# A change to a kernel

A Trainium2 kernel in raw Bass. Each change is traced through the code before it is run; then its result is given, and at the end why.

## The inputs

From the reference program:

~~~python
kernel_name = 'mk_prb_d1_jaxref_r8_a0e742'
~~~

The reference program's inputs, by name, type and shape:

~~~text
L0_attn_X: float32 [8, 256, 128]
L0_attn_W_q: float32 [128, 128]
L0_attn_W_k: float32 [128, 128]
L0_attn_W_v: float32 [128, 128]
L0_attn_b_q: float32 [128]
L0_attn_b_k: float32 [128]
L0_attn_b_v: float32 [128]
L0_ffn_Wqkv: float32 [6, 128, 3072]
L0_ffn_q_scale: float32 [6, 64]
L0_ffn_k_scale: float32 [6, 64]
L0_ffn_Wo: float32 [6, 1024, 128]
L0_ffn_ln_g: float32 [6, 128]
L0_ffn_ln_b: float32 [6, 128]
L0_ffn_W1: float32 [6, 128, 682]
L0_ffn_b1: float32 [6, 682]
L0_ffn_W2: float32 [6, 341, 128]
L0_ffn_b2: float32 [6, 128]
~~~

## The kernel

This version passes the check below. Parts that the changes do not touch are left out, as marked.

~~~python
from contextlib import ExitStack
import concourse.bass as bass
import numpy as np
from concourse import mybir
F32 = mybir.dt.float32
F32R = mybir.dt.float32r
BF16 = mybir.dt.bfloat16
ALU = mybir.AluOpType
ACT = mybir.ActivationFunctionType
AX = mybir.AxisListType
P = 128
SEQS, LEN = 8, 256
TILES = LEN // P
DEPTH, HEADS, DH, WIN = 6, 16, 64, 32
INNER = HEADS * DH
HD = DH // 2
PAIRS = HEADS // 2
HID = int(P * 4 * 2 / 3)
HCH = 3
HLAST = HID - 2 * P
STEPS = DEPTH * SEQS
CH = 512
CHH = CH // DH
QKV = 3 * INNER
WLOADS = 6
WCH = QKV // CH
MASKED = -1.0e30
DEEP = 4
QK_BANK, V_BANK = (2, 0, 1, 2, 0, 2, 0, 2), (1, 0, 1, 1)
EPS = 1e-5
def nth(per, n, e):
    return max(0, n * per + e)
def live(n):
    return 0 <= n < STEPS
def program(nc, X, Wq, Wk, Wv, bq, bk, bv, Wqkv, q_scale, k_scale, Wo, ln_g, ln_b, W1, b1, W2, b2,
            rot_base, masks, ident_f, out):
    ctx = ExitStack()
    with ctx:
        def sb(name, cols, dt=F32):
            return ctx.enter_context(nc.sbuf_tensor(name, [P, cols], dt))
        def sem(name):
            return ctx.enter_context(nc.semaphore(name))
        def sems(name, k):
            return [sem(f"{name}{i}") for i in range(k)]
        ident = sb("ident", P)
        identh = sb("identh", P, BF16)
        mask = sb("mask", 4 * 64, BF16)
        maskf = sb("maskf", 4 * 64)
        x_tok = sb("x_tok", SEQS * TILES * P)
        acc = sb("acc", SEQS * TILES * P)
        w_new = sb("w_new", QKV)
        w_hi = sb("w_hi", QKV, F32R)
        w_lo = sb("w_lo", QKV, F32R)
        w_o = sb("w_o", 2 * PAIRS * P)
        w_1 = sb("w_1", 2 * 2 * HID)
        w_2 = sb("w_2", 2 * HCH * P)
        b_1 = sb("b_1", 2 * HCH * DEPTH)
        gain = sb("gain", DEPTH)
        shift = sb("shift", DEPTH)
        rbase = sb("rbase", 4 * TILES * DH)
        scales = sb("scales", 2 * DEPTH * DH)
        rtab = sb("rtab", DEPTH * 4 * TILES * DH)
        xin = sb("xin", 2 * TILES * P)
        xs = sb("xs", 2 * TILES * P)
        x_hi = sb("x_hi", 2 * LEN, F32R)
        x_lo = sb("x_lo", 2 * LEN, F32R)
        sq = sb("sq", 2 * CH)
        t1 = sb("t1", 2 * CH)
        t2 = sb("t2", 2 * CH)
        rot = sb("rot", TILES * 4 * CH)
        n2 = sb("n2", TILES * 2 * HEADS)
        n2c = sb("n2c", TILES * 2 * HEADS)
# ... lines 73 to 79 left out
        eps = sb("eps", TILES)
        qt = sb("qt", PAIRS * LEN)
        kt = sb("kt", PAIRS * (WIN + LEN))
        v = sb("v", TILES * INNER)
        vb = sb("vb", TILES * INNER)
        es = sb("es", 2 * CH)
        m8 = sb("m8", 2 * PAIRS)
        s8 = sb("s8", 2 * PAIRS)
        r8 = sb("r8", 2 * PAIRS)
        pz = sb("pz", 2 * PAIRS * P)
        ot = sb("ot", PAIRS * LEN)
        stat = sb("stat", TILES * 6)
        mv = sb("mv", TILES * 2)
# ... lines 93 to 95 left out
        xg = sb("xg", LEN)
        gt = sb("gt", HCH * LEN)
        ht = sb("ht", HCH * LEN)
        place = 0
        def early(cols):
            nonlocal place
            place += cols
            return rot[:, place - cols:place]
        aw = early(3 * P)
        abv = early(P)
        axin = early(LEN)
        ax = early(LEN)
        aq = early(LEN)
        ak = early(LEN)
        av = early(2 * LEN)
        aprob = early(TILES * LEN)
        apt = early(TILES * LEN)
        abq = sb("abq", 2)
        st0 = sb("st0", SEQS * TILES * 6)
        mv0 = sb("mv0", SEQS * TILES * 2)
        ve0 = sb("ve0", SEQS * TILES)
        rs0 = sb("rs0", SEQS * TILES)
        am2 = sb("am2", TILES)
        as2 = sb("as2", TILES)
        ar2 = sb("ar2", TILES)
        bank = [ctx.enter_context(nc.psum_tensor(f"bank{i}", [P, CH], F32)) for i in range(8)]
        pQ = bank[0:3]
        pT, pS, pP, pO, pF = bank[3:8]
        s_const = sem("s_const")
        s_x = sem("s_x")
        s_wq = sem("s_wq")
        s_wh = sems("s_wh", WCH)
        s_wl = sems("s_wl", WCH)
        s_w = sem("s_w")
        s_zero = sem("s_zero")
        s_rbase = sem("s_rbase")
        s_x0 = sem("s_x0")
        s_xready = sem("s_xready")
        s_xin = sems("s_xin", 2)
        s_xt = sem("s_xt")
        s_xh = sem("s_xh")
        s_xl = sem("s_xl")
        s_qk = sem("s_qk")
        s_vp = sems("s_vp", 4)
        s_sq = sem("s_sq")
        s_rot = sem("s_rot")
# ... lines 142 to 148 left out
        s_rn = sem("s_rn")
        s_sc = sems("s_sc", 8)
        s_qt = sems("s_qt", 8)
        s_qte = sems("s_qte", 8)
        s_v = sems("s_v", 4)
        s_vb = sems("s_vb", TILES)
        s_s = sem("s_s")
        s_max = sem("s_max")
# ... lines 157 to 184 left out
        s_out = sem("s_out")
        def layer(n):
            return n // SEQS
        def par(n):
            return (n // SEQS) % 2
        def tokens(t, n, T, k=1):
            o = (n % SEQS) * (TILES * P) + T * P
            return t[:, o:o + k * P]
        def buffer(t, n, w):
            return t[:, (n % 2) * w:(n % 2 + 1) * w]
        def width(j):
            return P if j < HCH - 1 else HLAST
        def heads(a):
            return a.rearrange("p (h c) -> p h c", c=DH)
        def table(n, kind, T):
            off = layer(n) * (4 * TILES * DH) + (kind * TILES + T) * DH
            return rtab[:, off:off + DH]
        def over(a, k, w):
            return a.unsqueeze(2).to_broadcast([P, k, w])
        qt3 = qt[:, :].rearrange("p (a t) -> p a t", a=PAIRS)
        kt3 = kt[:, :].rearrange("p (a t) -> p a t", a=PAIRS)
        pz4 = pz[:, :].rearrange("p (b s c) -> p b s c", b=2, s=2)
        pz5 = pz[:, :].rearrange("p (b s h q) -> p b s h q", b=2, s=2, h=HEADS)
        ot6 = ot[:, :].rearrange("p (a t s l q) -> p a t s l q", a=PAIRS, t=TILES, s=2, l=2)
        def some(s):
            return 0 <= s < SEQS
        block = ctx.enter_context(nc.Block())
        @block.sync
        def _(sp):
            sp.dma_start(acc[:, :].rearrange("p (s t c) -> p s t c", s=SEQS, t=TILES),
                         X.rearrange("s (t p) c -> p s t c", p=P)).then_inc(s_x, 16)
            for dst, src in ((ident[:, :], ident_f), (maskf[:, :], masks),
                             (rbase[:, :], rot_base),
                             (aw[:, 0:P], Wq), (aw[:, P:2 * P], Wk), (aw[:, 2 * P:3 * P], Wv),
                             (abq[:, 0:1], bq.rearrange("(p a) -> p a", a=1)),
                             (abq[:, 1:2], bk.rearrange("(p a) -> p a", a=1)),
                             (abv[:, :], bv.partition_broadcast(P)),
                             (scales[:, 0:DEPTH * DH], q_scale.rearrange("l c -> (l c)").partition_broadcast(P)),
                             (scales[:, DEPTH * DH:], k_scale.rearrange("l c -> (l c)").partition_broadcast(P)),
                             ):
                sp.dma_start(dst, src).then_inc(s_const, 16)
            for dst, src in ((gain, ln_g), (shift, ln_b)):
                sp.dma_start(dst[:, :], src.rearrange("l c -> c l"), allow_slow_non_contiguous=True)\
                  .then_inc(s_const, 16)
            def weights(l):
                p = l % 2
                sp.wait_ge(s_w, max(0, l - 1) * 16 * WLOADS)
                sp.dma_start(w_o[:, p * PAIRS * P:(p + 1) * PAIRS * P].rearrange("p (a c) -> p a c", a=PAIRS),
                             Wo[l * INNER:(l + 1) * INNER, :].rearrange("(a p) c -> p a c", p=P)).then_inc(s_w, 16)
                sp.dma_start(w_1[:, p * 2 * HID:(p + 1) * 2 * HID], W1[l * P:(l + 1) * P, :]).then_inc(s_w, 16)
                for j in range(HCH):
                    rows = width(j)
                    o = (p * HCH + j) * P
                    sp.dma_start(w_2[0:rows, o:o + P], W2[l * HID + j * P:l * HID + j * P + rows, :])\
                      .then_inc(s_w, 16)
                o = (p * HCH + HCH - 1) * P
                sp.dma_start(w_2[HLAST:HLAST + 1, o:o + P], b2[l:l + 1, :]).then_inc(s_w, 16)
            def qkv_weights(l):
                for c in range(WCH):
                    sp.wait_ge(s_wl[c], l)
                sp.dma_start(w_new[:, :], Wqkv[l * P:(l + 1) * P, :]).then_inc(s_wq, 16)
            qkv_weights(0)
            for half in range(2):
                for j in range(HCH):
                    o, c = (half * HCH + j) * DEPTH, half * HID + j * P
                    sp.dma_start(b_1[0:width(j), o:o + DEPTH], b1[:, c:c + width(j)].rearrange("l c -> c l"),
                                 allow_slow_non_contiguous=True).then_inc(s_const, 16)
            weights(0)
            weights(1)
            qkv_weights(1)
            def shifted(n, dst, signal):
                src = tokens(x_tok, n, 0, TILES).rearrange("p (t c) -> p t c", t=TILES)
                dst = buffer(dst, n, LEN).rearrange("p (t c) -> p t c", t=TILES)
                h = P // 2
                sp.dma_start(dst[16:P, :, h:], src[15:P - 1, :, h:]).then_inc(signal, 16)
                sp.dma_start(dst[1:16, :, h:], src[0:15, :, h:]).then_inc(signal, 16)
                sp.dma_start(dst[0:1, 1, h:], src[P - 1:P, 0, h:]).then_inc(signal, 16)
                sp.dma_start(dst[:, :, 0:h], src[:, :, 0:h]).then_inc(signal, 16)
            def load_x(n):
                if n < SEQS:
                    sp.wait_ge(s_x0, n + 1)
                else:
                    sp.wait_ge(s_xready, n - SEQS + 1)
                sp.wait_ge(s_xt, nth(1, n, -1))
                shifted(n, xin, s_xin[n % 2])
            def load_xs(n):
                sp.wait_ge(s_mid, nth(TILES, n, TILES))
                sp.wait_ge(s_xn, nth(1, n, -1))
                shifted(n, xs, s_xs[n % 2])
            def copy_v0(n):
                for c in range(2):
                    sp.wait_ge(s_v[c], n + 1)
                sp.wait_ge(s_av, nth(4, n - 1, 2))
                sp.dma_start(vb[WIN:P, 0:INNER], v[0:P - WIN, 0:INNER]).then_inc(s_vb[0], 16)
            def copy_v1(n):
                for c in range(4):
                    sp.wait_ge(s_v[c], n + 1)
                sp.wait_ge(s_av, nth(4, n - 1, 4))
                sp.dma_start(vb[0:WIN, INNER:], v[P - WIN:P, 0:INNER]).then_inc(s_vb[1], 16)
                sp.dma_start(vb[WIN:P, INNER:], v[0:P - WIN, INNER:]).then_inc(s_vb[1], 16)
            def later_weights(n):
                if n % SEQS == 0 and 0 < n // SEQS < DEPTH - 1:
                    l = n // SEQS + 1
                    sp.wait_ge(s_xready, n)
                    weights(l)
                    qkv_weights(l)
            sp.wait_ge(s_zero, 2)
            def iteration(n):
                if live(n - 5):
                    later_weights(n - 5)
                if live(n - 3):
                    copy_v1(n - 3)
                if live(n - 1):
                    load_x(n - 1)
                if live(n - 3):
                    copy_v0(n - 3)
                if live(n - 4):
                    load_xs(n - 4)
            for n in range(STEPS + DEEP):
                iteration(n)
            sp.wait_ge(s_fin, 1)
            sp.dma_start(out.rearrange("s (t p) c -> p s t c", p=P),
                         acc[:, :].rearrange("p (s t c) -> p s t c", s=SEQS, t=TILES)).then_inc(s_out, 16)
            sp.wait_ge(s_out, 16)
        NCONST = 19
        @block.gpsimd
        def _(pool):
            g = nc.gpsimd
# ... lines 313 to 318 left out
            g.memset(kt[:, :], 0.0).then_inc(s_zero, 1)
            pool.wait_ge(s_l0, 2 * SEQS * TILES)
            g.tensor_scalar(ve0[:, :].unsqueeze(2), mv0[:, :].rearrange("p (k a) -> p k a", a=2)[:, :, 1:2],
                            EPS, 1.0, ALU.add, ALU.mult).then_inc(s_l0p, 1)
            pool.wait_ge(s_l0p, 1)
            g.tensor_tensor(rs0[:, :], ve0[:, :], minus_half[:, 0:SEQS * TILES], ALU.pow).then_inc(s_l0p, 1)
            pool.wait_ge(s_const, 16 * NCONST)
            rt = rtab[:, :].rearrange("p (l k t c) -> p l k t c", l=DEPTH, k=4, t=TILES)
            rb = rbase[:, :].rearrange("p (k t c) -> p k t c", k=4, t=TILES)
            sc = scales[:, :].rearrange("p (z l c) -> p z l c", z=2, l=DEPTH)
            for z in range(2):
                for T in range(TILES):
                    g.tensor_tensor(rt[:, :, 2 * z, T, :], sc[:, z],
                                    rb[:, 2 * z, T, :].unsqueeze(1).to_broadcast([P, DEPTH, DH]), ALU.mult)
                    for h in range(2):
                        last = g.tensor_tensor(
                            rt[:, :, 2 * z + 1, T, h * HD:(h + 1) * HD], sc[:, z, :, (1 - h) * HD:(2 - h) * HD],
                            rb[:, 2 * z + 1, T, h * HD:(h + 1) * HD].unsqueeze(1).to_broadcast([P, DEPTH, HD]),
                            ALU.mult)
            last.then_inc(s_rbase, 1)
            def split_lo(l, c):
                pool.wait_ge(s_wh[c], l + 1)
                w = slice(c * CH, (c + 1) * CH)
                g.tensor_tensor(w_lo[:, w], w_new[:, w], w_hi[:, w].bitcast(F32), ALU.subtract).then_inc(s_wl[c], 1)
            def next_lo(n, c):
                if n % SEQS == SEQS - 1 and n < STEPS - 1:
                    split_lo(layer(n) + 1, c)
            def add(n, i):
                pool.wait_ge(s_rot, nth(8, n, i + 1))
                pool.wait_ge(s_qt[i], n)
                b = (i % 2) * CH
                g.tensor_tensor(rot[:, i * CH:(i + 1) * CH], t1[:, b:b + CH], t2[:, b:b + CH], ALU.add)\
                 .then_inc(s_add, 1)
            def scale(n, i):
                T, m = i // 4, i % 4
                pool.wait_ge(s_add, nth(8, n, i + 1))
                pool.wait_ge(s_rn, nth(TILES, n, T + 1))
                c = heads(rot[:, i * CH:(i + 1) * CH])
                r = rnorm[:, T * 2 * HEADS + m * CHH:T * 2 * HEADS + (m + 1) * CHH]
                g.tensor_tensor(c, c, over(r, CHH, DH), ALU.mult).then_inc(s_sc[i], 1)
            def divide(n, u):
                pool.wait_ge(s_rec, nth(4, n, u + 1))
                e = heads(es[:, (u % 2) * CH:(u % 2 + 1) * CH])
                g.tensor_tensor(e, e, over(r8[:, (u % 2) * PAIRS:(u % 2 + 1) * PAIRS], PAIRS, DH), ALU.mult)\
                 .then_inc(s_p, 1)
            def deviation(n):
                pool.wait_ge(s_mv, 2 * n + 2)
                g.tensor_tensor(ve[:, :].unsqueeze(2), mv[:, :].rearrange("p (k a) -> p k a", a=2)[:, :, 1:2],
                                eps[:, :].unsqueeze(2), ALU.add).then_inc(s_ve, 1)
                pool.wait_ge(s_ve, n + 1)
                g.tensor_tensor(rstd[:, :], ve[:, :], minus_half[:, 0:TILES], ALU.pow).then_inc(s_rstd, 1)
            def normalise(n):
                pool.wait_ge(s_rstd, n + 1)
                pool.wait_ge(s_xnt, n)
                x = buffer(xs, n, LEN)
                for T in range(TILES):
                    last = g.tensor_scalar(xn[:, T * P:(T + 1) * P], x[:, T * P:(T + 1) * P], mv[:, 2 * T:2 * T + 1],
                                           rstd[:, T:T + 1], ALU.subtract, ALU.mult)
                last.then_inc(s_xn, 1)
            for c in range(WCH):
                split_lo(0, c)
            def iteration(n):
                if live(n - 4):
                    deviation(n - 4)
                if live(n - 1):
                    add(n - 1, 3)
                if live(n - 2):
                    divide(n - 2, 0)
                if live(n - 4):
                    normalise(n - 4)
                if live(n - 1):
                    next_lo(n - 1, 0)
                    add(n - 1, 4)
                if live(n - 2):
                    next_lo(n - 2, 5)
                if live(n - 1):
                    scale(n - 1, 1)
                    next_lo(n - 1, 1)
                    scale(n - 1, 3)
                    scale(n - 1, 0)
                if live(n - 2):
                    divide(n - 2, 1)
                    next_lo(n - 2, 4)
                if live(n - 1):
                    scale(n - 1, 2)
                    next_lo(n - 1, 2)
                    add(n - 1, 5)
                    next_lo(n - 1, 3)
                    scale(n - 1, 4)
                    add(n - 1, 6)
                if live(n - 2):
                    divide(n - 2, 2)
                if live(n - 1):
                    scale(n - 1, 6)
                    scale(n - 1, 5)
                    add(n - 1, 7)
                if live(n - 2):
                    divide(n - 2, 3)
                if live(n - 1):
                    scale(n - 1, 7)
                if live(n):
                    add(n, 0)
                    add(n, 1)
                    add(n, 2)
            for n in range(STEPS + DEEP):
                iteration(n)
        @block.scalar
        def _(act):
# ... lines 427 to 429 left out
            def first_copy_p(s):
                act.wait_ge(s_a["pt"], nth(1, s, 1))
                act.wait_ge(s_a["o"], nth(1, s - 1, 1))
                a.activation(apt[:, :], pP[:, :], ACT.Copy).then_inc(s_a["pte"], 1)
            def first_copy_x(s):
                act.wait_ge(s_a["t"], nth(1, s, 1))
                act.wait_ge(s_a["qkv"], nth(3, s - 1, 3))
                a.activation(ax[:, :], pT[:, 0:LEN], ACT.Copy).then_inc(s_a["x"], 1)
            def first_bias(s):
                act.wait_ge(s_a["qkv"], nth(3, s, 1))
                act.wait_ge(s_a["s"], nth(1, s - 1, 1))
                a.activation(aq[:, :], pQ[0][:, 0:LEN], ACT.Identity, bias=abq[:, 0:1]).then_inc(s_a["q"], 1)
                act.wait_ge(s_a["qkv"], nth(3, s, 2))
                a.activation(ak[:, :], pQ[1][:, 0:LEN], ACT.Identity, bias=abq[:, 1:2]).then_inc(s_a["k"], 1)
            def first_exps(s):
                act.wait_ge(s_a["neg"], nth(1, s, 1))
                act.wait_ge(s_a["pt"], nth(1, s - 1, 1))
                act.wait_ge(s_a["rec"], nth(1, s - 1, 1))
                for T in range(TILES):
                    a.activation(aprob[:, T * LEN:(T + 1) * LEN], pS[:, T * LEN:(T + 1) * LEN], ACT.Exp,
                                 scale=float(P) ** -0.5, bias=am2[:, T:T + 1],
                                 accum_out=as2[:, T:T + 1]).then_inc(s_a["exp"], 1)
            def first_attention(s):
                if some(s - 1):
                    first_copy_p(s - 1)
                if some(s + 1):
                    first_copy_x(s + 1)
                if some(s):
                    first_exps(s)
                if some(s + 1):
                    first_bias(s + 1)
            def split_hi(l, c):
                act.wait_ge(s_wq, 16 * (l + 1))
                if l:
                    if c < 4:
                        act.wait_ge(s_qk, nth(8, l * SEQS - 1, 4 + c + 1))
                    else:
                        act.wait_ge(s_vp[c - 2], l * SEQS)
                a.activation(w_hi[:, c * CH:(c + 1) * CH], w_new[:, c * CH:(c + 1) * CH], ACT.Copy).then_inc(s_wh[c], 1)
            def next_hi(n, c):
                if n % SEQS == SEQS - 1 and n < STEPS - 1:
                    split_hi(layer(n) + 1, c)
            for s in range(-1, SEQS + 1):
                first_attention(s)
                if 0 <= s < WCH:
                    split_hi(0, s)
            def exp_and_log():
                a.add_instruction(mybir.InstLoadActFuncSet(name=nc.get_next_instruction_name(),
                                                           engine=mybir.EngineType.Activation, act_func_set_id=6))
            def take_x(n):
                act.wait_ge(s_xt, n + 1)
                act.wait_ge(s_qk, nth(8, n - 1, 0))
                act.wait_ge(s_vp[3], nth(1, n, -1))
                a.activation(buffer(x_hi, n, LEN), pT[:, 0:LEN], ACT.Copy).then_inc(s_xh, 1)
            def square(n, i):
                act.wait_ge(s_qk, nth(8, n, i + 1))
                act.wait_ge(s_n2, nth(8, n, i - 1))
                a.activation(sq[:, (i % 2) * CH:(i % 2 + 1) * CH], pQ[QK_BANK[i]][:, :], ACT.Square)\
                 .then_inc(s_sq, 1)
            def copy_v(n, k):
                T = k // 2
                act.wait_ge(s_vp[k], n + 1)
                act.wait_ge(s_av, nth(4, n - 1, 2 * T + 1))
                act.wait_ge(s_vb[1], 32 * n)
                if T == 0:
                    act.wait_ge(s_vb[0], 16 * n)
                a.activation(v[:, k * CH:(k + 1) * CH], pQ[V_BANK[k]][:, :], ACT.Copy).then_inc(s_v[k], 1)
            def take_qk(n, i):
                T, m = i // 4, i % 4
                act.wait_ge(s_qt[i], n + 1)
                act.wait_ge(s_s, nth(4, n - 1, (1 if T == 0 and m < 2 else 3) + 1))
                pr = slice(4 * (m % 2), 4 * (m % 2) + 4)
                if m < 2:
                    dst = qt3[:, pr, T * P:(T + 1) * P]
                else:
                    dst = kt3[:, pr, WIN + T * P:WIN + (T + 1) * P]
                a.activation(dst, pT[:, :].rearrange("p (a t) -> p a t", a=4), ACT.Copy).then_inc(s_qte[i], 1)
            def norms(T):
                return slice(T * 2 * HEADS, (T + 1) * 2 * HEADS)
            def guard(n, T):
                act.wait_ge(s_n2, nth(8, n, 4 * T + 4))
                act.wait_ge(s_newton, nth(TILES, n - 1, T + 1))
                a.activation(n2c[:, norms(T)], n2[:, norms(T)], ACT.Relu, bias=tiny[:, 0:1]).then_inc(s_n2c, 1)
            def logarithm(n, T):
                act.wait_ge(s_n2c, nth(TILES, n, T + 1))
                a.activation(logs[:, norms(T)], n2c[:, norms(T)], ACT.Ln, bias=tiny[:, 1:2]).then_inc(s_log, 1)
            def first_root(n, T):
                act.wait_ge(s_log, nth(TILES, n, T + 1))
                act.wait_ge(s_rn, nth(TILES, n - 1, T + 1))
                a.activation(root[:, norms(T)], logs[:, norms(T)], ACT.Exp, scale=-0.5).then_inc(s_root, 1)
            def half_square(n, T):
                act.wait_ge(s_root, nth(TILES, n, T + 1))
                act.wait_ge(s_newton, nth(TILES, n - 1, T + 1))
                a.activation(half_sq[:, norms(T)], root[:, norms(T)], ACT.Square, scale=0.5 ** 0.5)\
                 .then_inc(s_half, 1)
            def exps(n, u):
                act.wait_ge(s_sub, nth(4, n, u + 1))
                e = es[:, (u % 2) * CH:(u % 2 + 1) * CH]
                a.activation(e, e, ACT.Exp, scale=8.0).then_inc(s_exp, 1)
            def take_p(n, u):
                act.wait_ge(s_pt, nth(4, n, u + 1))
                act.wait_ge(s_av, nth(4, n, u - 1))
                for s in range(2):
                    r = slice(64 * s, 64 * s + 64)
                    a.activation(pz4[r, u % 2, s, :], pP[r, :], ACT.Copy).then_inc(s_pte, 1)
            def take_o(n, u):
                T, al = u // 2, 1 - u % 2
                act.wait_ge(s_av, nth(4, n, u + 1))
                act.wait_ge(s_wo, nth(TILES, n - 1, T + 1))
                a.activation(ot6[:, :, T, :, al, :], pO[:, :].rearrange("p (a s q) -> p a s q", a=PAIRS, s=2),
                             ACT.Copy).then_inc(s_ot, 1)
            def affine(n):
                act.wait_ge(s_xnt, n + 1)
                act.wait_ge(s_hid, nth(HCH, n - 1, HCH))
                l = layer(n)
                a.activation(xg[:, :], pF[:, 0:LEN], ACT.Identity, bias=shift[:, l:l + 1], scale=gain[:, l:l + 1])\
                 .then_inc(s_xg, 1)
            def gelu(n, j):
                act.wait_ge(s_hid, nth(HCH, n, j + 1))
                act.wait_ge(s_hm, nth(HCH, n - 1, j + 1))
                w, o = width(j), (HCH + j) * DEPTH + layer(n)
                a.activation(gt[0:w, j * LEN:(j + 1) * LEN], pF[0:w, LEN:2 * LEN], ACT.Gelu, bias=b_1[0:w, o:o + 1])\
                 .then_inc(s_gg, 1)
                if j == HCH - 1:
                    exp_and_log()
            exp_and_log()
            def iteration(n):
                if live(n - 2):
                    exps(n - 2, 3)
                if live(n - 1):
                    copy_v(n - 1, 0)
                if live(n):
                    take_x(n)
                if live(n - 2):
                    take_o(n - 2, 0)
                if live(n - 1):
                    copy_v(n - 1, 1)
                if live(n - 4):
                    gelu(n - 4, 0)
                if live(n):
                    square(n, 0)
# ... lines 571 to 585 left out
                    square(n, 3)
                if live(n - 2):
                    take_o(n - 2, 2)
                if live(n - 4):
                    gelu(n - 4, 2)
                if live(n - 1):
                    exps(n - 1, 0)
                if live(n):
                    square(n, 4)
                    next_hi(n, 0)
                    guard(n, 0)
                    logarithm(n, 0)
                if live(n - 1):
                    take_qk(n - 1, 7)
                if live(n - 2):
                    take_p(n - 2, 3)
                if live(n - 1):
                    exps(n - 1, 1)
                if live(n):
                    first_root(n, 0)
                if live(n - 1):
                    copy_v(n - 1, 3)
                    next_hi(n - 1, 5)
                if live(n):
                    half_square(n, 0)
                    square(n, 5)
                    next_hi(n, 1)
                if live(n - 1):
                    take_p(n - 1, 0)
                if live(n - 2):
                    take_o(n - 2, 3)
                if live(n - 1):
                    copy_v(n - 1, 2)
                    next_hi(n - 1, 4)
                if live(n):
                    square(n, 6)
                    next_hi(n, 2)
                    take_qk(n, 1)
                if live(n - 1):
                    exps(n - 1, 2)
                if live(n):
                    square(n, 7)
                    next_hi(n, 3)
                if live(n - 3):
                    affine(n - 3)
                if live(n):
                    take_qk(n, 3)
                    guard(n, 1)
                    logarithm(n, 1)
                    first_root(n, 1)
                    half_square(n, 1)
                    take_qk(n, 0)
# ... lines 638 to 640 left out
                if live(n):
                    take_qk(n, 4)
            for n in range(STEPS + DEEP):
                iteration(n)
        @block.vector
        def _(dve):
# ... lines 647 to 659 left out
            def first_normalise(s):
                for k in range(TILES * s, TILES * (s + 1)):
                    last = d.tensor_scalar(x_tok[:, k * P:(k + 1) * P], acc[:, k * P:(k + 1) * P],
                                           mv0[:, 2 * k:2 * k + 1], rs0[:, k:k + 1], ALU.subtract, ALU.mult)
                last.then_inc(s_x0, 1)
            def first_take_in(s):
                dve.wait_ge(s_x0, nth(1, s, 1))
                dve.wait_ge(s_a["t"], nth(1, s - 1, 1))
                d.tensor_copy(axin[:, :], x_tok[:, bass.ds(s * LEN, LEN)]).then_inc(s_a["xin"], 1)
            def first_maxima(s):
                dve.wait_ge(s_a["s"], nth(1, s, 1))
                dve.wait_ge(s_a["exp"], nth(2, s - 1, 2))
                d.tensor_reduce(am2[:, :], pS[:, :].rearrange("p (t k) -> p t k", t=TILES), op=ALU.max, axis=AX.X)\
                 .then_inc(s_a["max"], 1)
                dve.wait_ge(s_a["max"], nth(1, s, 1))
                d.tensor_scalar(am2[:, :], am2[:, :], -float(P) ** -0.5, None, ALU.mult).then_inc(s_a["neg"], 1)
            def first_bias(s):
                dve.wait_ge(s_a["qkv"], nth(3, s, 3))
                dve.wait_ge(s_a["o"], nth(1, s - 2, 1))
                d.tensor_tensor(av[:, bass.ds((s % 2) * LEN, LEN)].rearrange("p (t c) -> p t c", t=TILES),
                                pF[:, 0:LEN].rearrange("p (t c) -> p t c", t=TILES),
                                abv[:, :].unsqueeze(1).to_broadcast([P, TILES, P]), ALU.add).then_inc(s_a["v"], 1)
            def first_add(s):
                dve.wait_ge(s_a["rec"], nth(1, s, 1))
                dve.wait_ge(s_a["o"], nth(1, s, 1))
                for T in range(TILES):
                    o = acc[:, bass.ds(s * LEN + T * P, P)]
                    last = d.scalar_tensor_tensor(out=o, in0=pO[:, T * P:(T + 1) * P], scalar=ar2[:, T:T + 1],
                                                  in1=o, op0=ALU.mult, op1=ALU.add)
                last.then_inc(s_a["done"], 1)
            def first_reciprocals(s):
                dve.wait_ge(s_a["exp"], nth(2, s, 2))
                dve.wait_ge(s_a["done"], nth(1, s - 1, 1))
                d.reciprocal(ar2[:, :], as2[:, :]).then_inc(s_a["rec"], 1)
            def first_attention(s):
                if some(s):
                    first_maxima(s)
                if some(s + 2):
                    first_take_in(s + 2)
                if some(s + 1):
                    first_bias(s + 1)
                if some(s - 1):
                    first_add(s - 1)
                if some(s):
                    first_reciprocals(s)
# ... lines 705 to 714 left out
            def rest(n):
                dve.wait_ge(s_xh, n + 1)
                d.tensor_tensor(buffer(x_lo, n, LEN), pT[:, 0:LEN], buffer(x_hi, n, LEN).bitcast(F32), ALU.subtract)\
                 .then_inc(s_xl, 1)
# ... lines 719 to 730 left out
            def squares(n, i):
                T, m, b = i // 4, i % 4, (i % 2) * CH
                dve.wait_ge(s_sq, nth(8, n, i + 1))
                dve.wait_ge(s_n2c, nth(TILES, n - 1, T + 1))
                d.tensor_reduce(n2[:, T * 2 * HEADS + m * CHH:T * 2 * HEADS + (m + 1) * CHH],
                                heads(sq[:, b:b + CH]), op=ALU.add, axis=AX.X).then_inc(s_n2, 1)
            def norms(T):
                return slice(T * 2 * HEADS, (T + 1) * 2 * HEADS)
            def newton_half(n, T):
                dve.wait_ge(s_half, nth(TILES, n, T + 1))
                d.scalar_tensor_tensor(out=newton[:, norms(T)], in0=n2c[:, norms(T)], scalar=1e-24,
                                       in1=half_sq[:, norms(T)], op0=ALU.add, op1=ALU.mult).then_inc(s_newton, 1)
            def newton_root(n, T):
                dve.wait_ge(s_newton, nth(TILES, n, T + 1))
                for i in range(4 * T, 4 * T + 4):
                    dve.wait_ge(s_sc[i], n)
                d.scalar_tensor_tensor(out=rnorm[:, norms(T)], in0=newton[:, norms(T)], scalar=1.5,
                                       in1=root[:, norms(T)], op0=ALU.subtract, op1=ALU.mult).then_inc(s_rn, 1)
            def eight(t, u):
                return t[:, (u % 2) * PAIRS:(u % 2 + 1) * PAIRS]
            def maxima(n, u):
                dve.wait_ge(s_s, nth(4, n, u + 1))
                d.tensor_reduce(eight(m8, u), heads(pS[:, :]), op=ALU.max, axis=AX.X).then_inc(s_max, 1)
            def less_max(n, u):
                dve.wait_ge(s_max, nth(4, n, u + 1))
                dve.wait_ge(s_pt, nth(4, n, u - 1))
                d.tensor_tensor(heads(es[:, (u % 2) * CH:(u % 2 + 1) * CH]), heads(pS[:, :]),
                                over(eight(m8, u), PAIRS, DH), ALU.subtract).then_inc(s_sub, 1)
            def sums(n, u):
                dve.wait_ge(s_exp, nth(4, n, u + 1))
                d.tensor_reduce(eight(s8, u), heads(es[:, (u % 2) * CH:(u % 2 + 1) * CH]), op=ALU.add, axis=AX.X)\
                 .then_inc(s_sum, 1)
            def reciprocals(n, u):
                dve.wait_ge(s_sum, nth(4, n, u + 1))
                d.reciprocal(eight(r8, u), eight(s8, u)).then_inc(s_rec, 1)
            def middle(n, T):
                dve.wait_ge(s_wo, nth(TILES, n, T + 1))
                o = tokens(x_tok, n, T)
                d.tensor_tensor(o, pO[:, 0:P], o, ALU.add).then_inc(s_mid, 1)
            def stats(n):
                dve.wait_ge(s_xs[n % 2], 64 * (n // 2) + 64)
                x = buffer(xs, n, LEN)
                for T in range(TILES):
                    d.bn_stats(stat[:, T * 6:(T + 1) * 6], x[:, T * P:(T + 1) * P]).then_inc(s_st, 1)
            def moments(n):
                dve.wait_ge(s_st, 2 * n + 2)
                dve.wait_ge(s_xn, n)
                for T in range(TILES):
                    d.bn_aggr(mv[:, T * 2:(T + 1) * 2], stat[:, T * 6:(T + 1) * 6]).then_inc(s_mv, 1)
            def gated(n, j):
                dve.wait_ge(s_gg, nth(HCH, n, j + 1))
                dve.wait_ge(s_down, n)
                w, o, c = width(j), j * DEPTH + layer(n), slice(j * LEN, (j + 1) * LEN)
                d.scalar_tensor_tensor(out=ht[0:w, c], in0=pF[0:w, 0:LEN], scalar=b_1[0:w, o:o + 1], in1=gt[0:w, c],
                                       op0=ALU.add, op1=ALU.mult).then_inc(s_hm, 1)
            def finish(n):
                dve.wait_ge(s_down, n + 1)
                o = tokens(x_tok, n, 0, TILES)
                d.tensor_tensor(o, pF[:, 0:LEN], o, ALU.add).then_inc(s_xready, 1)
# ... lines 790 to 863 left out
            for n in range(STEPS + DEEP):
                iteration(n)
            dve.wait_ge(s_xready, STEPS)
            d.tensor_tensor(acc[:, :], acc[:, :], x_tok[:, :], ALU.add).then_inc(s_fin, 1)
        @block.tensor
        def _(pe):
            t = nc.tensor
            def mm(o, l, r, start=True, stop=True):
                return t.matmul(o, l, r, start=start, stop=stop, skip_group_check=True)
# ... lines 873 to 882 left out
            def first_turn_x(s):
                pe.wait_ge(s_a["xin"], nth(1, s, 1))
                pe.wait_ge(s_a["x"], nth(1, s - 1, 1))
                for T in range(TILES):
                    last = t.transpose(pT[:, T * P:(T + 1) * P], axin[:, T * P:(T + 1) * P], ident[:, :])
                last.then_inc(s_a["t"], 1)
            def first_scores(s):
                pe.wait_ge(s_a["q"], nth(1, s, 1))
                pe.wait_ge(s_a["k"], nth(1, s, 1))
                pe.wait_ge(s_a["exp"], nth(2, s - 1, 2))
                for T in range(TILES):
                    last = mm(pS[:, T * LEN:(T + 1) * LEN], aq[:, T * P:(T + 1) * P], ak[:, :])
                last.then_inc(s_a["s"], 1)
# ... lines 896 to 914 left out
            def first_attention(s):
                if some(s - 1):
                    first_turn_p(s - 1)
                if some(s + 1):
                    first_turn_x(s + 1)
                if some(s):
                    first_scores(s)
                if some(s + 1):
                    first_project(s + 1)
                if some(s - 1):
                    first_values(s - 1)
# ... lines 926 to 929 left out
            pe.wait_ge(s_a["done"], SEQS)
            pe.wait_ge(s_w, 2 * 16 * WLOADS)
            def freed(*uses):
                for signal, per, n, e in uses:
                    if live(n):
                        pe.wait_ge(signal, nth(per, n, e))
                        return
            def take_in(n):
                pe.wait_ge(s_xin[n % 2], 64 * (n // 2) + 64)
                x = buffer(xin, n, LEN)
                for T in range(TILES):
                    last = t.transpose(pT[:, T * P:(T + 1) * P], x[:, T * P:(T + 1) * P], ident[:, :])
                last.then_inc(s_xt, 1)
            def product(n, o, T, c):
                x, w = slice(T * P, (T + 1) * P), slice(c * CH, (c + 1) * CH)
                hi, lo = buffer(x_hi, n, LEN), buffer(x_lo, n, LEN)
                mm(o[:, :], hi[:, x], w_hi[:, w], stop=False)
                mm(o[:, :], hi[:, x], w_lo[:, w], start=False, stop=False)
                return mm(o[:, :], lo[:, x], w_hi[:, w], start=False)
            def project(n, i):
                pe.wait_ge(s_xl, n + 1)
                if i < 4:
                    pe.wait_ge(s_wl[i], layer(n) + 1)
                product(n, pQ[QK_BANK[i]], i // 4, i % 4).then_inc(s_qk, 1)
            def project_v(n, k):
                pe.wait_ge(s_xl, n + 1)
                if k < 2:
                    pe.wait_ge(s_wl[4 + k], layer(n) + 1)
                product(n, pQ[V_BANK[k]], k // 2, 4 + k % 2).then_inc(s_vp[k], 1)
            def turn_qk(n, i):
                pe.wait_ge(s_sc[i], n + 1)
                for k in range(4):
                    last = t.transpose(pT[:, k * P:(k + 1) * P], rot[:, i * CH + k * P:i * CH + (k + 1) * P],
                                       ident[:, :])
                last.then_inc(s_qt[i], 1)
            def scores(n, u):
                T, al = u // 2, 1 - u % 2
                for i in range(0 if u < 2 else 2, 4 * T + 4):
                    pe.wait_ge(s_qte[i], n + 1)
                first = int(T == 0 and al == 0)
                mm(pS[:, :], identh[:, :],
                   mask[:, first * 128:first * 128 + 128].unsqueeze(1).to_broadcast([P, PAIRS // 2, 128]),
                   stop=False)
                for half in range(PAIRS // 2):
                    for s in range(2):
                        w = 4 * T + al + 2 * s
                        c = half * 128 + s * 64
                        for odd in range(2):
                            pair = 2 * half + odd
                            for hh in range(2):
                                r, o = 64 * hh, 64 * odd + 32 * hh
                                last = mm(pS[o:o + WIN, c:c + 64],
                                          qt3[r:r + DH, pair, WIN * w:WIN * w + WIN],
                                          kt3[r:r + DH, pair, WIN * w:WIN * w + 64],
                                          start=False, stop=half == PAIRS // 2 - 1)
                last.then_inc(s_s, 1)
            def turn_p(n, u):
                pe.wait_ge(s_p, nth(4, n, u + 1))
                for k in range(4):
                    c = (u % 2) * CH + k * P
                    last = t.transpose(pP[:, k * P:(k + 1) * P], es[:, c:c + P], ident[:, :])
                last.then_inc(s_pt, 1)
            def values(n, u):
# ... lines 993 to 997 left out
                else:
                    pe.wait_ge(s_vb[T], (32 if T else 16) * (n + 1))
                src = v if al else vb
                for h in range(HEADS):
# ... lines 1002 to 1006 left out
            def project_out(n, T):
                pe.wait_ge(s_w, (layer(n) + 1) * 16 * WLOADS)
                pe.wait_ge(s_ot, nth(4, n, 2 * T + 2))
                for pair in range(PAIRS):
                    w = (par(n) * PAIRS + pair) * P
                    last = mm(pO[:, 0:P], ot[:, pair * LEN + T * P:pair * LEN + (T + 1) * P], w_o[:, w:w + P],
                              start=pair == 0, stop=pair == PAIRS - 1)
                last.then_inc(s_wo, 1)
            def turn_normal(n):
                pe.wait_ge(s_xn, n + 1)
                for T in range(TILES):
                    last = t.transpose(pF[:, T * P:(T + 1) * P], xn[:, T * P:(T + 1) * P], ident[:, :])
                last.then_inc(s_xnt, 1)
            def hidden(n, j):
                pe.wait_ge(s_xg, n + 1)
                for half in range(2):
                    w = (par(n) * 2 + half) * HID + j * P
                    last = mm(pF[0:width(j), half * LEN:(half + 1) * LEN], w_1[:, w:w + width(j)], xg[:, :])
                last.then_inc(s_hid, 1)
            def down(n):
                pe.wait_ge(s_hm, nth(HCH, n, HCH))
                for T in range(TILES):
                    for j in range(HCH):
# ... lines 1030 to 1175 left out
_INS = ["X", "W_q", "W_k", "W_v", "b_q", "b_k", "b_v"]
_FFN = ["Wqkv", "q_scale", "k_scale", "Wo", "ln_g", "ln_b", "W1", "b1", "W2", "b2"]
_FLAT = {"Wqkv": (DEPTH * P, QKV), "Wo": (DEPTH * INNER, P), "W1": (DEPTH * P, 2 * HID), "W2": (DEPTH * HID, P)}
def kernel(**inputs):
# ... lines 1180 to 1190 left out
    args = [nc.dram_tensor(n, a.shape, mybir.dt.from_np(a.dtype), kind="ExternalInput").ap()
            for n, a in arrays.items()]
    out = nc.dram_tensor("out", (SEQS, LEN, P), F32, kind="ExternalOutput").ap()
# ... lines 1194 to 1197 left out
~~~

## The check

Each version is built for the chip and then run in the instruction-level simulator with its race detector on. The run must end, and the outputs must be finite and agree with the reference within bounds. A version can fail by a data race, a semaphore race, a deadlock, NaN or inf, wrong values, a read of memory that it has not written, or a refusal by the build. The simulator fills memory that was never written with NaN and refuses most reads of bytes that still belong to an earlier tile. The race detector takes semaphore waits and drains, with what follows from them, as order. Queue order serves between TensorE's matmuls and transposes, except in the row-tile case below; on another engine it does not order a compute instruction's write after an earlier compute instruction's read, whatever the distance. It also counts as data races, when nothing orders them, two engines on one PSUM bank and 32-partition quadrant, reads included; two matmuls from different row tiles of one tiling mode into one bank and quadrant; and two Pool instructions in which different Q7 cores both read or both write the same 16 partitions, the cores being counted from each operand's start partition. A wait on an engine's compute instruction covers its earlier compute instructions. Most reads of SBUF or PSUM bytes last written under another tensor's name are refused, padding included.

## Change 1, to the kernel above

~~~diff
--- before.py
+++ after.py
@@ -26,6 +26,7 @@
 WCH = QKV // CH
 MASKED = -1.0e30
 DEEP = 4
+SPLIT_FROM = 1
 QK_BANK, V_BANK = (2, 0, 1, 2, 0, 2, 0, 2), (1, 0, 1, 1)
 EPS = 1e-5
 def nth(per, n, e):
@@ -49,16 +50,14 @@
         x_tok = sb("x_tok", SEQS * TILES * P)
         acc = sb("acc", SEQS * TILES * P)
         w_new = sb("w_new", QKV)
-        w_hi = sb("w_hi", QKV, F32R)
-        w_lo = sb("w_lo", QKV, F32R)
+        w_hi = sb("w_hi", 2 * QKV, F32R)
+        w_lo = sb("w_lo", 2 * QKV, F32R)
         w_o = sb("w_o", 2 * PAIRS * P)
         w_1 = sb("w_1", 2 * 2 * HID)
         w_2 = sb("w_2", 2 * HCH * P)
         b_1 = sb("b_1", 2 * HCH * DEPTH)
         gain = sb("gain", DEPTH)
         shift = sb("shift", DEPTH)
-        rbase = sb("rbase", 4 * TILES * DH)
-        scales = sb("scales", 2 * DEPTH * DH)
         rtab = sb("rtab", DEPTH * 4 * TILES * DH)
         xin = sb("xin", 2 * TILES * P)
         xs = sb("xs", 2 * TILES * P)
@@ -110,6 +109,8 @@
         av = early(2 * LEN)
         aprob = early(TILES * LEN)
         apt = early(TILES * LEN)
+        scales = early(2 * DEPTH * DH)
+        rbase = gt[:, 0:4 * TILES * DH]
         abq = sb("abq", 2)
         st0 = sb("st0", SEQS * TILES * 6)
         mv0 = sb("mv0", SEQS * TILES * 2)
@@ -124,8 +125,8 @@
         s_const = sem("s_const")
         s_x = sem("s_x")
         s_wq = sem("s_wq")
-        s_wh = sems("s_wh", WCH)
-        s_wl = sems("s_wl", WCH)
+        s_wh = sem("s_wh")
+        s_wl = sem("s_wl")
         s_w = sem("s_w")
         s_zero = sem("s_zero")
         s_rbase = sem("s_rbase")
@@ -226,22 +227,25 @@
             for dst, src in ((gain, ln_g), (shift, ln_b)):
                 sp.dma_start(dst[:, :], src.rearrange("l c -> c l"), allow_slow_non_contiguous=True)\
                   .then_inc(s_const, 16)
-            def weights(l):
+            def weights(l, part):
                 p = l % 2
-                sp.wait_ge(s_w, max(0, l - 1) * 16 * WLOADS)
-                sp.dma_start(w_o[:, p * PAIRS * P:(p + 1) * PAIRS * P].rearrange("p (a c) -> p a c", a=PAIRS),
-                             Wo[l * INNER:(l + 1) * INNER, :].rearrange("(a p) c -> p a c", p=P)).then_inc(s_w, 16)
-                sp.dma_start(w_1[:, p * 2 * HID:(p + 1) * 2 * HID], W1[l * P:(l + 1) * P, :]).then_inc(s_w, 16)
-                for j in range(HCH):
+                if part == 0:
+                    sp.wait_ge(s_w, max(0, l - 1) * 16 * WLOADS)
+                    sp.dma_start(w_o[:, p * PAIRS * P:(p + 1) * PAIRS * P].rearrange("p (a c) -> p a c", a=PAIRS),
+                                 Wo[l * INNER:(l + 1) * INNER, :].rearrange("(a p) c -> p a c", p=P)).then_inc(s_w, 16)
+                elif part == 1:
+                    sp.dma_start(w_1[:, p * 2 * HID:(p + 1) * 2 * HID], W1[l * P:(l + 1) * P, :]).then_inc(s_w, 16)
+                elif part < 5:
+                    j = part - 2
                     rows = width(j)
                     o = (p * HCH + j) * P
                     sp.dma_start(w_2[0:rows, o:o + P], W2[l * HID + j * P:l * HID + j * P + rows, :])\
                       .then_inc(s_w, 16)
-                o = (p * HCH + HCH - 1) * P
-                sp.dma_start(w_2[HLAST:HLAST + 1, o:o + P], b2[l:l + 1, :]).then_inc(s_w, 16)
+                else:
+                    o = (p * HCH + HCH - 1) * P
+                    sp.dma_start(w_2[HLAST:HLAST + 1, o:o + P], b2[l:l + 1, :]).then_inc(s_w, 16)
             def qkv_weights(l):
-                for c in range(WCH):
-                    sp.wait_ge(s_wl[c], l)
+                sp.wait_ge(s_wl, l * WCH)
                 sp.dma_start(w_new[:, :], Wqkv[l * P:(l + 1) * P, :]).then_inc(s_wq, 16)
             qkv_weights(0)
             for half in range(2):
@@ -249,8 +253,9 @@
                     o, c = (half * HCH + j) * DEPTH, half * HID + j * P
                     sp.dma_start(b_1[0:width(j), o:o + DEPTH], b1[:, c:c + width(j)].rearrange("l c -> c l"),
                                  allow_slow_non_contiguous=True).then_inc(s_const, 16)
-            weights(0)
-            weights(1)
+            for l in range(2):
+                for part in range(WLOADS):
+                    weights(l, part)
             qkv_weights(1)
             def shifted(n, dst, signal):
                 src = tokens(x_tok, n, 0, TILES).rearrange("p (t c) -> p t c", t=TILES)
@@ -283,15 +288,20 @@
                 sp.dma_start(vb[0:WIN, INNER:], v[P - WIN:P, 0:INNER]).then_inc(s_vb[1], 16)
                 sp.dma_start(vb[WIN:P, INNER:], v[0:P - WIN, INNER:]).then_inc(s_vb[1], 16)
             def later_weights(n):
-                if n % SEQS == 0 and 0 < n // SEQS < DEPTH - 1:
-                    l = n // SEQS + 1
+                l, k = n // SEQS + 1, n % SEQS
+                if n < SEQS or l >= DEPTH:
+                    return
+                if k == 0:
                     sp.wait_ge(s_xready, n)
-                    weights(l)
+                if k < 3:
+                    weights(l, 2 * k)
+                    weights(l, 2 * k + 1)
+            def later_qkv(n):
+                l, k = n // SEQS + 2, n % SEQS
+                if k == SEQS - 1 and l < DEPTH:
                     qkv_weights(l)
             sp.wait_ge(s_zero, 2)
             def iteration(n):
-                if live(n - 5):
-                    later_weights(n - 5)
                 if live(n - 3):
                     copy_v1(n - 3)
                 if live(n - 1):
@@ -300,6 +310,10 @@
                     copy_v0(n - 3)
                 if live(n - 4):
                     load_xs(n - 4)
+                if live(n - 5):
+                    later_weights(n - 5)
+                if live(n - 2):
+                    later_qkv(n - 2)
             for n in range(STEPS + DEEP):
                 iteration(n)
             sp.wait_ge(s_fin, 1)
@@ -337,11 +351,12 @@
                             ALU.mult)
             last.then_inc(s_rbase, 1)
             def split_lo(l, c):
-                pool.wait_ge(s_wh[c], l + 1)
-                w = slice(c * CH, (c + 1) * CH)
-                g.tensor_tensor(w_lo[:, w], w_new[:, w], w_hi[:, w].bitcast(F32), ALU.subtract).then_inc(s_wl[c], 1)
-            def next_lo(n, c):
-                if n % SEQS == SEQS - 1 and n < STEPS - 1:
+                pool.wait_ge(s_wh, l * WCH + c + 1)
+                f, w = slice(c * CH, (c + 1) * CH), slice((l % 2) * QKV + c * CH, (l % 2) * QKV + (c + 1) * CH)
+                g.tensor_tensor(w_lo[:, w], w_new[:, f], w_hi[:, w].bitcast(F32), ALU.subtract).then_inc(s_wl, 1)
+            def next_lo(n):
+                c = n % SEQS - SPLIT_FROM
+                if 0 <= c < WCH and layer(n) < DEPTH - 1:
                     split_lo(layer(n) + 1, c)
             def add(n, i):
                 pool.wait_ge(s_rot, nth(8, n, i + 1))
@@ -387,23 +402,17 @@
                 if live(n - 4):
                     normalise(n - 4)
                 if live(n - 1):
-                    next_lo(n - 1, 0)
                     add(n - 1, 4)
-                if live(n - 2):
-                    next_lo(n - 2, 5)
                 if live(n - 1):
                     scale(n - 1, 1)
-                    next_lo(n - 1, 1)
                     scale(n - 1, 3)
                     scale(n - 1, 0)
                 if live(n - 2):
                     divide(n - 2, 1)
-                    next_lo(n - 2, 4)
+                    next_lo(n - 2)
                 if live(n - 1):
                     scale(n - 1, 2)
-                    next_lo(n - 1, 2)
                     add(n - 1, 5)
-                    next_lo(n - 1, 3)
                     scale(n - 1, 4)
                     add(n - 1, 6)
                 if live(n - 2):
@@ -460,14 +469,18 @@
                     first_bias(s + 1)
             def split_hi(l, c):
                 act.wait_ge(s_wq, 16 * (l + 1))
-                if l:
+                if l > 1:
+                    last = (l - 1) * SEQS - 1
                     if c < 4:
-                        act.wait_ge(s_qk, nth(8, l * SEQS - 1, 4 + c + 1))
+                        act.wait_ge(s_qk, nth(8, last, 4 + c + 1))
                     else:
-                        act.wait_ge(s_vp[c - 2], l * SEQS)
-                a.activation(w_hi[:, c * CH:(c + 1) * CH], w_new[:, c * CH:(c + 1) * CH], ACT.Copy).then_inc(s_wh[c], 1)
-            def next_hi(n, c):
-                if n % SEQS == SEQS - 1 and n < STEPS - 1:
+                        for k in range(2):
+                            act.wait_ge(s_vp[c - 4 + 2 * k], last + 1)
+                f, w = slice(c * CH, (c + 1) * CH), slice((l % 2) * QKV + c * CH, (l % 2) * QKV + (c + 1) * CH)
+                a.activation(w_hi[:, w], w_new[:, f], ACT.Copy).then_inc(s_wh, 1)
+            def next_hi(n):
+                c = n % SEQS - SPLIT_FROM
+                if 0 <= c < WCH and layer(n) < DEPTH - 1:
                     split_hi(layer(n) + 1, c)
             for s in range(-1, SEQS + 1):
                 first_attention(s)
@@ -558,6 +571,7 @@
                     exps(n - 2, 3)
                 if live(n - 1):
                     copy_v(n - 1, 0)
+                    next_hi(n - 1)
                 if live(n):
                     take_x(n)
                 if live(n - 2):
@@ -592,7 +606,6 @@
                     exps(n - 1, 0)
                 if live(n):
                     square(n, 4)
-                    next_hi(n, 0)
                     guard(n, 0)
                     logarithm(n, 0)
                 if live(n - 1):
@@ -605,27 +618,22 @@
                     first_root(n, 0)
                 if live(n - 1):
                     copy_v(n - 1, 3)
-                    next_hi(n - 1, 5)
                 if live(n):
                     half_square(n, 0)
                     square(n, 5)
-                    next_hi(n, 1)
                 if live(n - 1):
                     take_p(n - 1, 0)
                 if live(n - 2):
                     take_o(n - 2, 3)
                 if live(n - 1):
                     copy_v(n - 1, 2)
-                    next_hi(n - 1, 4)
                 if live(n):
                     square(n, 6)
-                    next_hi(n, 2)
                     take_qk(n, 1)
                 if live(n - 1):
                     exps(n - 1, 2)
                 if live(n):
                     square(n, 7)
-                    next_hi(n, 3)
                 if live(n - 3):
                     affine(n - 3)
                 if live(n):
@@ -941,20 +949,21 @@
                     last = t.transpose(pT[:, T * P:(T + 1) * P], x[:, T * P:(T + 1) * P], ident[:, :])
                 last.then_inc(s_xt, 1)
             def product(n, o, T, c):
-                x, w = slice(T * P, (T + 1) * P), slice(c * CH, (c + 1) * CH)
+                w0 = (layer(n) % 2) * QKV + c * CH
+                x, w = slice(T * P, (T + 1) * P), slice(w0, w0 + CH)
                 hi, lo = buffer(x_hi, n, LEN), buffer(x_lo, n, LEN)
                 mm(o[:, :], hi[:, x], w_hi[:, w], stop=False)
                 mm(o[:, :], hi[:, x], w_lo[:, w], start=False, stop=False)
                 return mm(o[:, :], lo[:, x], w_hi[:, w], start=False)
             def project(n, i):
                 pe.wait_ge(s_xl, n + 1)
-                if i < 4:
-                    pe.wait_ge(s_wl[i], layer(n) + 1)
+                if n % SEQS == 0:
+                    pe.wait_ge(s_wl, layer(n) * WCH + i % 4 + 1)
                 product(n, pQ[QK_BANK[i]], i // 4, i % 4).then_inc(s_qk, 1)
             def project_v(n, k):
                 pe.wait_ge(s_xl, n + 1)
-                if k < 2:
-                    pe.wait_ge(s_wl[4 + k], layer(n) + 1)
+                if n % SEQS == 0:
+                    pe.wait_ge(s_wl, layer(n) * WCH + 4 + k % 2 + 1)
                 product(n, pQ[V_BANK[k]], k // 2, 4 + k % 2).then_inc(s_vp[k], 1)
             def turn_qk(n, i):
                 pe.wait_ge(s_sc[i], n + 1)
~~~

### Trace

1. Hunks in order.
- `SPLIT_FROM = 1` is added.
- `w_hi` and `w_lo` grow to `2 * QKV` columns; the separate `rbase` and `scales` tensors go.
- `scales` becomes an `early` slice of `rot`, and `rbase` a slice of `gt`.
- `s_wh` and `s_wl` become single semaphores.
- SP: `weights(l, part)` is cut into six parts, `qkv_weights` waits once, `later_weights` is spread and moved, and `later_qkv` is new.
- Pool: `split_lo` and `next_lo` use a half by layer parity, one chunk per sequence.
- ACT: `split_hi` and `next_hi` do likewise, with waits on layer l-2.
- PE: `product` reads the parity half; the `s_wl` waits are made only when `n % SEQS == 0`.

2. Space. Growth is 2 * 12288 - 2048 - 3072 = 19456 bytes, so is there room? In fp32 columns:
- ident 128, identh 64, mask 128, maskf 256, x_tok and acc 4096, w_new 3072: 7744.
- w_hi and w_lo 12288: 20032.
- w_o 2048, w_1 1364, w_2 768, b_1/gain/shift 48, rtab 3072: 27332.
- xin/xs/x_hi/x_lo 2048, sq/t1/t2 3072, rot 4096, n2/n2c 128, eps 2: 36678.
- qt 2048, kt 2304, v/vb 4096, es 1024, m8/s8/r8 48, pz/ot 4096, stat/mv 16: 50310.
- xg 256, gt/ht 1536, the small ones 168: 52270 columns, or 209080 bytes.

The Trainium skill's SBUF page leaves about 208 KiB, so about 3,800 bytes remain. Some declarations are in left-out lines. The names used elsewhere (`logs`, `root`, `half_sq`, `newton`, `rnorm` at 64 each, `tiny` 2, `minus_half` at least 16, `xn` 256, `ve` and `rstd` 2 each) come to about 598 columns, or 2392 bytes. That fits by roughly 1.4 KB. It is tight and partly inferred.

3. Aliased tables. The `early` slices up to `apt` take 384+128+256+256+256+256+512+512+512 = 3072 columns. `scales` takes 3072 to 3840 of rot's 4096, so no first-phase buffer overlaps it. `rbase` is 512 of gt's 768 columns. The DMAs write both before `pool.wait_ge(s_const, 16 * NCONST)`; 11 + 2 + 6 = 19 agrees. The bytes are read under the same tensor names.

4. Can `add(0, 6)` overwrite `scales` unordered? Pool queue order does not order a write after an earlier read. `add` waits `s_rot`, which the rotation on DVE raises. The body of `rotate` is left out, but it consumes `rtab`, written by Pool with `last.then_inc(s_rbase, 1)`. A legal read of `rtab` must be ordered after those writes, by that wait or by a chain of other waits, and that order covers the earlier Pool reads of `scales` and `rbase`. The new access thus hangs on the dependency that `rtab` already imposes. For `gt`, the first write is `gelu(0, 0)` after `s_hid`, `s_xg`, `s_xnt` and the whole attention of sequence 0, downstream of the same signal.

5. Single counters. ACT issues `split_hi(0, s)` for s = 0..5, then `next_hi(n)` with c = n % 8 - 1. n = 1..6 gives layer 1, c = 0..5; n = 9..14 gives layer 2; n = 33..38 gives layer 5. Increments come in order l*6 + c + 1 from one engine. Pool waits exactly that value and raises `s_wl` in the same order. No wait can be met by a different chunk's increment.

6. `w_new` reuse. `qkv_weights(l)` waits `s_wl >= 6l`, so every Pool read of layer l-1 is done. Each Pool read had waited `s_wh`, so the ACT reads are done as well. `later_qkv` fires at n = 7, 15, 23, 31 for l = 2..5; n = 39 gives 6 and is skipped. ACT waits `s_wq >= 48` for layer 2, which needs all three loads. These loads are serialised by the preceding splits.

7. Reuse of a half. `split_hi(2, c)` at n = 9 writes half 0, last read by layer 0. `last` = 7. For c < 4 it waits `s_qk >= 56 + 5 + c`, which is `project(7, 4 + c)`, the T = 1 use. For c = 4 it waits `s_vp[0]` and `s_vp[2]` at 8; for c = 5, `s_vp[1]` and `s_vp[3]`. Both V token tiles are covered. `w_lo` is read in the same products, and Pool follows through `s_wh`. Layer 1 writes fresh half 1, so it needs no wait. Layer 5 writes half 1 with last = 31, the end of layer 3. The previous Pool read of `w_hi` is ordered through PE's `s_wl` wait.

8. PE reads. At n = 8, `project` waits 6 + i % 4 + 1 and `project_v` waits 6 + 4 + k % 2 + 1 = 11 or 12. For n = 9..15 the wait is dropped, yet PE has passed the wait for every chunk at n = 8, and the half is not rewritten until `split_hi(3, c)`, which waits for n = 15. Offsets are 3072 + c * 512, ending at 6144, in bounds.

9. Deadlock on the layer split? `next_hi(6)` is in ACT iteration 7, before `take_x(7)`. `next_lo(6)` is in Pool iteration 8 beside `divide(6, 1)`, whose `exps(6, 1)` is in ACT iteration 7. Nothing there needs `take_in(8)` or `project(8, ...)`. The PE `iteration` is left out, but all of chunk 5's sources precede sequence 8's work.

10. Deadlock on SP? `later_qkv(7)` is in SP iteration 9 and waits `s_wl >= 12`, from Pool iteration 8. That Pool part needs `load_x(7)` and `load_xs(4)`, both in SP iteration 8. ACT first needs the result in `next_hi(9)`, iteration 10, while `load_x(9)` itself comes after it on SP. No cycle appears. The same pattern repeats at 15, 23 and 31.

11. Spread weights. n = 8 waits `s_xready >= 8`, so layer 0's use of parity 0 is finished; parts 0,1 go out at n = 8, 2,3 at 9 and 4,5 at 10. SP has already passed the wait for the later parts. n = 32..34 load layer 5. PE's `s_w >= 288` in `project_out(16)` needs all 18 DMAs. Could `weights(3, 0)` help meet it? It is issued in SP iteration 21 after `load_xs(17)`, which waits `s_mid` from `project_out(17)`, itself past 288. Therefore it cannot.

12. Moving `later_weights` behind `load_xs` delays it: `finish(7)` is needed in SP iteration 13, while `gelu(7, 2)` is in ACT iteration 11. There is slack.

13. Legality and left-over calls. Pool still subtracts SBUF operands and ACT still copies SBUF to an F32R tile; only offsets differ. All six old `next_hi(n, c)` and `next_lo(n, c)` calls are removed, and the removed waits have their counterparts in steps 5 to 8.

14. Weighing. No fault is found. The riskiest new access is the rewrite of a `w_hi` half during the following layer, closed by `act.wait_ge(s_qk, nth(8, last, 4 + c + 1))` and the paired `s_vp` waits. The remaining doubts are the tight space total and the unseen `s_rbase` wait. The forecast is a pass.

Verdict before the run: it passes the check (chance of passing: 87 in 100).

### Result

The version passed the check. It also gave the right result on a Trainium2 chip.

## Why change 1 passed

A near version deadlocked:

~~~text
DeadlockException: Deadlock detected!
simulate(): machine quiescent with 17 timeline(s) still parked — deadlock:
  Core 0: PL waits for ACT, ACT waits for PE, PE waits for PL.
  Core 0: PL is stuck at I-1353 (TensorTensor, kernel.py:356): s_wh (Sem103) is 6 and must be >= 7. ACT I-4815 (Activation, kernel.py:481) would add 1, but comes 64 instructions after I-4715, where ACT is stuck; 29 more instructions would add to it.
  Core 0: ACT is stuck at I-4715 (EventSemaphore, just before kernel.py:520): s_qt2 (Sem140) is 1 and must be >= 2. PE I-18559 (Matmult, kernel.py:972) would add 1, but c
~~~

From that version to this one:

~~~diff
--- before.py
+++ after.py
@@ -410,6 +410,5 @@
                 if live(n - 2):
                     divide(n - 2, 1)
-                if live(n - 1):
-                    next_lo(n - 1)
+                    next_lo(n - 2)
                 if live(n - 1):
                     scale(n - 1, 2)
@@ -573,4 +572,5 @@
                 if live(n - 1):
                     copy_v(n - 1, 0)
+                    next_hi(n - 1)
                 if live(n):
                     take_x(n)
@@ -628,5 +628,4 @@
                 if live(n - 1):
                     copy_v(n - 1, 2)
-                    next_hi(n - 1)
                 if live(n):
                     square(n, 6)
~~~

The easiest break was a cycle across three queues. Pool's `split_lo` waits for ACT, ACT's `take_qk` waits for PE, and PE's `turn_qk` waits for Pool's `scale`.

In the near version `next_lo(n - 1)` stood before `scale(n - 1, 2)`. In Pool iteration 2 it asked for `s_wh` >= 7, which is layer 1, chunk 0. ACT's `next_hi(1)` came only after `copy_v(1, 2)`, 64 instructions behind the point where ACT was stuck at `s_qt2` >= 2. That is `take_qk(1, 2)`. PE's transpose for it waits `s_sc[i]` >= 2 from `scale(1, 2)`, behind the stuck Pool instruction. The message is cut before PE's own wait, so this last link is likely, read from `turn_qk`.

Here `next_lo(n - 2)` handles that chunk in Pool iteration 3, after `scale(1, 2)` of iteration 2. `next_hi(n - 1)` stands early in ACT iteration 2. The preceding `divide(n - 2, 1)` already needs `exps(n - 2, 1)`, which ACT issues after `next_hi(n - 2)` in the same ACT iteration. The `s_wh` wait therefore adds no new dependence. The rule, that each queue waits in its issue order, comes from the code and the message.

The trace in hindsight. The forecast was right. Step 9 decided it: it placed `next_hi(6)` in ACT iteration 7, `next_lo(6)` in Pool iteration 8, and tied the latter to `divide(6, 1)` and `exps(6, 1)`. It tested only the last chunk and did not name the Pool, ACT, PE loop through `scale`, nor follow chunk 0, where the near version stopped. The pass settles the space doubt of step 2, whose 209080 bytes recount correctly, and, for the simulator, the ordering that step 4 inferred from an unseen `s_rbase` wait. Step 2's left-out declarations, and the left-out PE `iteration` behind steps 7, 9 and 10, were partly guesses. The chip run shows right results on trn2, not the absence of every race.

To carry over. When work is spread into in-order queues that wait on each other, check for each inserted wait what its own queue still owes behind it and what the producer must pass first; here an earlier wait on the same queue (`divide`) already implied the new one.
